# A change to a kernel

A Trainium2 kernel in raw Bass. Each change is traced through the code before it is run; then its result is given, and at the end why.

## The inputs

From the reference program:

~~~python
kernel_name = 'mk_prb_d1_jaxref_r8_7fb352'
~~~

The reference program's inputs, by name, type and shape:

~~~text
L0_attn_x: float32 [4, 1024, 128]
L0_attn_ln1_w: float32 [128]
L0_attn_ln1_b: float32 [128]
L0_attn_wqkv_w: float32 [128, 384]
L0_attn_wg_w: float32 [128, 128]
L0_attn_wo_w: float32 [128, 128]
L0_attn_gn_w: float32 [2]
L0_attn_gn_b: float32 [2]
L0_attn_ln2_w: float32 [128]
L0_attn_ln2_b: float32 [128]
L0_attn_w1_w: float32 [128, 128]
L0_attn_w1_b: float32 [128]
L0_attn_w2_w: float32 [128, 128]
L0_attn_w2_b: float32 [128]
L0_ffn_Wfc_s: float32 [128, 512]
L0_ffn_bfc_s: float32 [512]
L0_ffn_Wproj_s: float32 [512, 128]
L0_ffn_bproj_s: float32 [128]
L0_ffn_Wr: float32 [128, 8]
L0_ffn_Wfc: float32 [8, 128, 512]
L0_ffn_bfc: float32 [8, 512]
L0_ffn_Wproj: float32 [8, 512, 128]
L0_ffn_bproj: float32 [8, 128]
~~~

## The kernel

This version passes the check below. Parts that the changes do not touch are left out, as marked.

~~~python
from contextlib import ExitStack
import numpy as np
import concourse.bass as bass
from concourse import mybir
ALU = mybir.AluOpType
ACT = mybir.ActivationFunctionType
AX = mybir.AxisListType
F32 = mybir.dt.float32
F16 = mybir.dt.float16
I32 = mybir.dt.int32
P = 128
B, S, D = 4, 1024, 128
TILES = B * S // P
GROUPS = TILES // 4
TB = S // P
NH, HD, ROT = 2, 64, 32
E, HID = 8, 512
HC = HID // P
EPS = 1e-5
SW = 2 * P
RT = 2 * B * S // SW + E
BLOCKS = RT // 2
NBH = B * NH
XS = 4096.0
TOP = 14
# ... lines 26 to 36 left out
    both = lambda a: np.stack([a * scale, a / scale], 1)
# ... lines 38 to 40 left out
    row = np.arange(P)
# ... lines 42 to 58 left out
def pipeline(eng, outer, inner, stages):
    longest = max(lag for lag, _ in stages)
    filled = (longest + 1) // inner + 1
    def step(o, i):
        for lag, fn in stages:
            oo, ii = o + (i - lag) // inner, (i - lag) % inner
            if not isinstance(oo, int) or 0 <= oo < outer:
                fn(oo, ii)
# ... lines 67 to 77 left out
    for i in range(longest):
        step(outer, i)
def written_out(outer, inner, stages):
    for step in range(outer * inner + max(lag for lag, _ in stages)):
        for lag, fn in stages:
            if 0 <= step - lag < outer * inner:
                fn((step - lag) // inner, (step - lag) % inner)
def groups(stages):
    written_out(1, GROUPS, [(lag, lambda o, i, fn=fn: fn(i)) for lag, fn in stages])
def by_group(fn):
    return lambda b, u: fn(2 * b + u - (TB - 2)) if u >= TB - 2 else None
def by_sequence(fn):
    return lambda b, u: fn(b) if u == TB - 1 else None
def wait(eng, sem, n):
    if not isinstance(n, int) or n > 0:
        eng.wait_ge(sem, n)
def build(nc, a, const, cols, out):
    with ExitStack() as ctx:
        def sb(name, shape, dt=F32):
            return ctx.enter_context(nc.sbuf_tensor(name, shape, dt))
        def sem(name):
            return ctx.enter_context(nc.semaphore(name))
        bank = [ctx.enter_context(nc.psum_tensor(f"bank{i}", [P, 512], F32)) for i in range(2)]
        pairs = [ctx.enter_context(nc.psum_tensor(f"bank{n}_{n + 1}", [P, 2, 512], F32)) for n in (2, 4)]
        pair = pairs[0]
        bank += [m[:, j, :] for m in pairs for j in range(2)]
        bank += [ctx.enter_context(nc.psum_tensor(f"bank{i}", [P, 512], F32)) for i in range(6, 8)]
        slots_x = nc.dram_tensor("slots_x", (RT * SW, D), F32, kind="Internal").ap()
        slots_y = nc.dram_tensor("slots_y", (RT * SW, D), F32, kind="Internal").ap()
        cst = sb("cst", [P, const.shape[1]])
        C = {k: cst[:, lo:hi] for k, (lo, hi) in cols.items()}
# ... lines 109 to 115 left out
        wo, w1, w2 = sb("wo", [P, D]), sb("w1", [P, D]), sb("w2", [P, D])
# ... lines 117 to 132 left out
        N_ROWS = 41
        x_all = sb("x_all", [P, TILES, D])
        xn_all = sb("xn_all", [P, TILES, D])
        xnT = sb("xnT", [P, TILES * P])
        hT = sb("hT", [P, TILES * P])
        gate_all = sb("gate_all", [P, TILES * P])
        y2_all = gate_all[:, :].rearrange("p (t d) -> p t d", d=D)
        ret_all = sb("ret_all", [P, TILES * P])
        stats = sb("stats", [P, GROUPS, 4, 6])
        mv = sb("mv", [P, GROUPS, 4, 2])
# ... lines 143 to 157 left out
        qk = work[:, 1024:3072].rearrange("p (r n) -> p r n", r=8)
        rt1_r, rt2_r = sb("rt1", [P, 2, 2, NH, ROT]), sb("rt2", [P, 2, 2, NH, ROT])
        qkT = [m[:, j * 256:(j + 1) * 256] for m in (work[:, 3072:4096], tr[:, :, :].rearrange("p r n -> p (r n)")) for j in range(4)]
        vd = hr[:, :, :, :].rearrange("p r u n -> p (r u) n")
        stm = wproj[:, 3072:4096].rearrange("p (r h n) -> p r h n", r=4, h=NH)
        rs = sb("rs", [P, 4, D])
        yg = sb("yg", [P, 4, 2, D])
        ob = wfc[:, 3072:4096].rearrange("p (r u n) -> p r u n", r=2, u=4)
        lg = sb("lg", [P, TILES, E])
        oh1, oh2 = sb("oh1", [P, TILES, E]), sb("oh2", [P, TILES, E])
        spare = ret_all[:, :]
        ta, tb = (spare[:, j * 256:(j + 1) * 256].rearrange("p (t e) -> p t e", e=E) for j in range(2))
        m1, m2, im = sb("m1", [P, TILES]), sb("m2", [P, TILES]), sb("im", [P, TILES])
        dd, g1, g2 = sb("dd", [P, TILES]), sb("g1", [P, TILES]), sb("g2", [P, TILES])
        tot, cum, posn = (spare[:, j * 256:(j + 1) * 256].rearrange("p (e t) -> p e t", e=E) for j in range(2, 5))
        cnt, pad, endp, adj = (sb(n, [P, E]) for n in ("cnt", "pad", "endp", "adj"))
        cnti = sb("cnti", [P, E], I32)
        idx1, idx2 = sb("idx1", [P, TILES], I32), sb("idx2", [P, TILES], I32)
        ended = ret_all[0:1, 1280:1280 + RT * E].rearrange("p (j e) -> p j e", e=E)
        tile_e = sb("tile_e", [1, RT])
        off_w, off_b, off_y = (sb(n, [1, RT], I32) for n in ("off_w", "off_b", "off_y"))
        gst, gmv = sb("gst", [P, B, 2, 6]), sb("gmv", [P, B, 2])
        gdev, gsq, gnm, gva, gvb, gna, gnc = (sb(n, [P, B]) for n in ("gdev", "gsq", "gnm", "gva", "gvb", "gna", "gnc"))
        yn_r = wproj[:, 2048:3072].rearrange("p (r n) -> p r n", r=2)
        yT, zT, aT = (wfc[:, j * 1024:(j + 1) * 1024].rearrange("p (r n) -> p r n", r=2) for j in range(3))
        names = """x_in2 x_in3 x_in4 x_in5 x_in6 x_in7
            tables_in cst_in vec_in win_in wr_in wshared_in wexp_in watt_in zero_in x_in0 x_in1 zeroed pre_pe pre_act ve_ready r_ready
            xn_done tr_ready xnt_done ht_done lg_ready link_v link_p mask_ready rank_ready dd_ready ex_ready idx_ready off_ready scattered
            fc_ready gs_done proj_ready acc_done xs_in0 xs_in1 xt_ready xt_copied h_ready hs_copied ht2_ready hb_done gelu_done y_ready
            ys_done st_done0 st_done1 roped qkt_ready st_ready state_ready o_ready gath0 gath1 gath2 gath3 combined gsum_ready
            gtot_ready gmean_ready gsq_ready gtot2_ready gve_ready gr_ready gac_ready mish_exp rsq sp_passed stats_landed st1 ag1 st2 ag2
            bias_done rot_parts part_sums xy_done yn_done tg_ready wo_ready ve2_ready r2_ready z0_done t2_ready m1_ready m2_ready fin_ready
            out_done0 out_done1 clamped const drained0 drained1 drained2 drained4 drained5 drained6 drained7 g_kept g_ready gna_ready
            mish_steps gst_done trh_ready r2n_ready h0_done raw_done temps_free amax_ready amaxt_ready arow_ready abc_ready scale_ready high_done low_done split_done xh_done xl_done
            qkv_ready rs_zero yt_done""".split()
        s = {n: sem(n) for n in names}
        block = ctx.enter_context(nc.Block())
        x_d = a["L0_attn_x"].rearrange("b (t p) d -> p (b t) d", p=P)
        out_d = out.rearrange("b (t p) d -> p (b t) d", p=P)
        one_row = lambda v: v.rearrange("(o n) -> o n", o=1)
        @block.sync
        def _(sp):
            def sp_wait(sem, n):
                wait(sp, sem, n)
                if not isinstance(n, int):
                    sp.sem_inc(s["sp_passed"], 1)
            def load_x(k):
                sp.dma_start(x_all[:, 4 * k:4 * k + 4, :], x_d[:, 4 * k:4 * k + 4, :]).then_inc(s[f"x_in{k}"], 16)
            load_x(0)
            late = cols["ropec"][0]
            sp.dma_start(cst[:, 0:late], const[:, 0:late]).then_inc(s["cst_in"], 16)
            for k in range(1, GROUPS):
                load_x(k)
            for i, v in enumerate((a["L0_attn_ln1_w"], a["L0_attn_ln1_b"], a["L0_attn_ln2_w"], a["L0_attn_ln2_b"], a["L0_attn_w1_b"])):
                sp.dma_start(rows[R_L1W + i:R_L1W + i + 1, :], one_row(v)).then_inc(s["vec_in"], 16)
            sp.dma_start(rows[R_FC:R_FC + E * HC, :], a["L0_ffn_bfc"].rearrange("e (c p) -> (e c) p", p=P)).then_inc(s["vec_in"], 16)
            sp.dma_start(rows[R_FCS:R_FCS + HC, :], a["L0_ffn_bfc_s"].rearrange("(c p) -> c p", p=P)).then_inc(s["vec_in"], 16)
            sp.dma_start(out_rows[0:1, :], one_row(a["L0_attn_w2_b"])).then_inc(s["vec_in"], 16)
            sp.dma_start(out_rows[1:2, :], one_row(a["L0_ffn_bproj_s"])).then_inc(s["vec_in"], 16)
            sp.dma_start(gn_rows[:, 0:1], a["L0_attn_gn_w"].rearrange("(n o) -> n o", o=1)).then_inc(s["vec_in"], 16)
            sp.dma_start(gn_rows[:, 1:2], a["L0_attn_gn_b"].rearrange("(n o) -> n o", o=1)).then_inc(s["vec_in"], 16)
            sp.dma_start(wr[:, :], a["L0_ffn_Wr"]).then_inc(s["wr_in"], 16)
            sp.dma_start(wfc_s[:, :], a["L0_ffn_Wfc_s"]).then_inc(s["wshared_in"], 16)
            sp.dma_start(wproj_s[:, :, :], a["L0_ffn_Wproj_s"].rearrange("(c p) d -> p c d", p=P)).then_inc(s["wshared_in"], 16)
            sp.dma_start(wg[:, :], a["L0_attn_wg_w"]).then_inc(s["wshared_in"], 16)
            sp.wait_ge(s["zero_in"], 1)
            sp.dma_start(slots_x.rearrange("(p q n) d -> p q (n d)", p=P, n=2), zeros[:, :].unsqueeze(1).broadcast_to([P, RT * SW // P // 2, 256])).then_inc(s["zeroed"], 16)
            sp.dma_start(wproj[:, :].rearrange("p (e c d) -> p e c d", e=E, c=HC), a["L0_ffn_Wproj"].rearrange("e (c p) d -> p e c d", p=P)).then_inc(s["watt_in"], 16)
            sp.wait_ge(s["temps_free"], 1)
            sp.dma_start(wfc32.rearrange("p (e n) -> p e n", e=E), a["L0_ffn_Wfc"].rearrange("e p n -> p e n")).then_inc(s["wexp_in"], 16)
            sp.dma_start(bproj[:, :], one_row(a["L0_ffn_bproj"].rearrange("e d -> (e d)")).broadcast_to([P, E * D])).then_inc(s["watt_in"], 16)
            for h in range(NH):
                sp.dma_start(w_in[:, :].rearrange("p (s h d) -> p s h d", s=3, h=NH)[:, :, h, :],
                             a["L0_attn_wqkv_w"].rearrange("p (h s d) -> p s h d", h=NH, s=3)[:, :, h, :]).then_inc(s["win_in"], 16)
            sp.dma_start(cst[:, late:], const[:, late:]).then_inc(s["tables_in"], 16)
            for w, v in ((wo, "wo"), (w1, "w1"), (w2, "w2")):
                sp.dma_start(w[:, :], a[f"L0_attn_{v}_w"]).then_inc(s["watt_in"], 16)
            def load_slots(o, i):
                read, n, q = 2 * o + i - 1, 16 * o, 2 * o + i
                sp_wait(s["xt_ready"], read)
                sp_wait(s[f"xs_in{i}"], n)
                sp.dma_start(xin[:, i, :, :], slots_x.rearrange("(q u p) d -> q p u d", u=4, p=P)[bass.ds(q, 1)].rearrange("q p u d -> p (q u) d")).then_inc(s[f"xs_in{i}"], 16)
            def store_slots(o, i):
                done, n, q = 4 * o + 2 * i + 2, 16 * o, 2 * o + i
                sp_wait(s["ys_done"], done)
                sp_wait(s[f"st_done{i}"], n)
                sp.dma_start(slots_y.rearrange("(q u p) d -> q p u d", u=4, p=P)[bass.ds(q, 1)].rearrange("q p u d -> p (q u) d"), ys[:, i, :, :]).then_inc(s[f"st_done{i}"], 16)
            sp.wait_ge(s["scattered"], 16 * 2 * TILES)
            sp.wait_ge(s["proj_ready"], GROUPS)
            pipeline(sp, BLOCKS // 2, 2, [(0, load_slots), (3, store_slots)])
            def store_out(o, i):
                done, n, t = 2 * o + i + 1, 16 * o, 8 * o + 4 * i
                sp_wait(s["fin_ready"], done)
                sp_wait(s[f"out_done{i}"], n)
                sp.dma_start(out_d[:, bass.ds(t, 4), :], ob[:, i, :, :]).then_inc(s[f"out_done{i}"], 16)
            pipeline(sp, B, 2, [(0, store_out)])
            sp.wait_ge(s["out_done0"], 16 * B)
            sp.wait_ge(s["out_done1"], 16 * B)
        @block.tensor
        def _(pe):
# ... lines 258 to 260 left out
            pe.matmul(bank[6][:, 0:D], ones[0:2, 0:P], out_rows[:, :], start=True, stop=True)
            pe.matmul(bank[6][:, D:D + 2], C["heads"][0:NH, :], gn_rows[:, :], start=True, stop=True).then_inc(s["pre_pe"], 1)
            pe.wait_ge(s["wr_in"], 16)
            def p1_transpose(k):
                i = k % 2
                pe.wait_ge(s["xn_done"], k + 1)
                wait(pe, s["xnt_done"], k - 1)
                for u in range(4):
                    last = pe.transpose(bank[i][:, u * P:(u + 1) * P], xn_all[:, 4 * k + u, :], ident)
                last.then_inc(s["tr_ready"], 1)
            def p1_transpose_h(k):
                pe.wait_ge(s["h0_done"], k + 1)
                wait(pe, s["ht_done"], k)
                for u in range(4):
                    last = pe.transpose(bank[5][:, u * P:(u + 1) * P], hr[:, k % 2, u, :], ident)
                last.then_inc(s["trh_ready"], 1)
            def p1_logits(k):
                pe.wait_ge(s["xnt_done"], k + 1)
                for u in range(4):
                    at = 4 * k + u
                    last = pe.matmul(bank[4][:, at * E:(at + 1) * E], xnT[:, at * P:(at + 1) * P], wr[:, :], start=True, stop=True)
                last.then_inc(s["lg_ready"], 1)
            groups([(0, p1_transpose), (1, p1_logits)])
            def ranks():
                pe.wait_ge(s["mask_ready"], 1)
                pe.matmul(bank[6][:, 256:512], C["before"], ta[:, :, :].rearrange("p t e -> p (t e)"), start=True, stop=True)
                pe.matmul(bank[6][:, 0:256], ones[:, 0:P], ta[:, :, :].rearrange("p t e -> p (t e)"), start=True, stop=True).then_inc(s["rank_ready"], 1)
            def fc(k):
                for c in range(HC):
                    wait(pe, s["gs_done"], HC * (k - 1) + c + 1)
                    pe.matmul(bank[c][:, :], wfc_s[:, c * P:(c + 1) * P], xnT[:, k * 512:(k + 1) * 512], start=True, stop=True).then_inc(s["fc_ready"], 1)
            def gate_mm(k):
                pe.wait_ge(s["ht_done"], k + 1)
                wait(pe, s["clamped"], k)
                pe.matmul(bank[4][:, :], wg[:, :], hT[:, k * 512:(k + 1) * 512], start=True, stop=True).then_inc(s["g_ready"], 1)
            def proj(k):
                pe.wait_ge(s["gs_done"], HC * (k + 1))
                wait(pe, s["acc_done"], k)
                for u in range(4):
                    for c in range(HC):
                        last = pe.matmul(bank[7][:, u * P:(u + 1) * P], gs[:, k % 2, c, u * P:(u + 1) * P], wproj_s[:, c, :], start=(c == 0), stop=(c == HC - 1))
                last.then_inc(s["proj_ready"], 1)
            def largest(k):
                if k == 1:
                    pe.wait_ge(s["amax_ready"], 1)
                    pe.transpose(bank[6][0:1, 0:P], amax[:, :], ident).then_inc(s["amaxt_ready"], 1)
                if k == 2:
                    pe.wait_ge(s["arow_ready"], 1)
                    pe.matmul(bank[6][:, 0:1], ones[0:1, 0:P], amax_row[:, :], start=True, stop=True).then_inc(s["abc_ready"], 1)
            ranks()
            pe.wait_ge(s["wshared_in"], 48)
# ... lines 312 to 316 left out
            def expert(o, i):
                return pe.value_load(off_w[0:1, bass.ds(4 * o + i, 1)], min_val=0, max_val=(E - 1) * HID)
            def x_transpose(o, i):
                if i % 2 == 0:
                    pe.wait_ge(s[f"xs_in{i // 2}"], 16 * (o + 1))
                    wait(pe, s["xl_done"], 2 * o + i // 2 - 1)
                    for v in range(4):
                        last = pe.transpose(bank[i // 2][:, v * P:(v + 1) * P], xin[:, i // 2, v, :], ident)
                    last.then_inc(s["xt_ready"], 1)
            def up(o, i):
                e = expert(o, i)
                if i % 2 == 0:
                    pe.wait_ge(s["xl_done"], 2 * o + i // 2 + 1)
                wait(pe, s["hb_done"], 4 * o + i - 1)
                for c in range(HC):
                    to = pairs[i % 2][:, :, :].rearrange("p b n -> p (b n)")[:, c * SW:(c + 1) * SW]
                    for j, (w, x) in enumerate(((0, xh), (0, xl), (1, xh))):
                        last = pe.matmul(to, wfc16[:, w, bass.ds(e + c * P, P)], x[:, i // 2, i % 2 * SW:(i % 2 + 1) * SW], start=(j == 0), stop=(j == 2))
                last.then_inc(s["h_ready"], 1)
            def down(o, i):
                k = 4 * o + i
                e = expert(o, i)
                pe.wait_ge(s["gelu_done"], k + 1)
                wait(pe, s["ys_done"], k - 1)
                for v in range(2):
                    for c in range(HC):
                        last = pe.matmul(bank[6 + i % 2][:, v * P:(v + 1) * P], hb[i % 4][:, c * SW + v * P:c * SW + (v + 1) * P], wproj[:, bass.ds(e + c * D, D)],
                                         start=(c == 0), stop=(c == HC - 1))
                last.then_inc(s["y_ready"], 1)
# ... lines 346 to 349 left out
            used = dict.fromkeys(range(8), 0)
            def take(n):
                if n >= 6 and used[n] == 0:
                    pe.wait_ge(s["ys_done"], RT)
                wait(pe, s[f"drained{n}"], used[n])
                used[n] += 1
            def project(b, u):
                k = TB * b + u
                take(0)
                pe.matmul(bank[0][:, 0:384], hT[:, k * P:(k + 1) * P], w_in[:, :], start=True, stop=True).then_inc(s["qkv_ready"], 1)
            def qk_transpose(b, u):
                k = TB * b + u
                pe.wait_ge(s["roped"], k + 1)
                take(1)
                for j in range(2):
                    last = pe.transpose(bank[1][:, j * P:(j + 1) * P], qk[:, u % 8, j * P:(j + 1) * P], ident)
                last.then_inc(s["qkt_ready"], 1)
            def scores(b, u):
                k = TB * b + u
                pe.wait_ge(s["drained1"], k + 1)
                take(2)
                for h in range(NH):
                    hp = slice(h * HD, (h + 1) * HD)
                    last = pe.matmul(pair[:, h, 0:P], qkT[u][hp, P:2 * P], qkT[u][hp, 0:P], start=True, stop=True)
                last.then_inc(s["st_ready"], 1)
                pe.wait_ge(s["drained0"], k + 1)
                take(4)
                pe.matmul(bank[4][:, 0:D], qk[:, u % 8, P:2 * P], vd[:, u % 8, :], start=(u == 0), stop=True, skip_group_check=True).then_inc(s["state_ready"], 1)
            def outputs(b, u):
                k = TB * b + u
                pe.wait_ge(s["drained2"], k + 1)
                wait(pe, s["drained4"], k)
                take(5)
                if u > 0:
                    pe.matmul(bank[5][:, 0:P], rs[:, (u - 1) % 4, :], qkT[u][:, 0:P], start=True, stop=False, skip_group_check=True)
                for h in range(NH):
                    hp = slice(h * HD, (h + 1) * HD)
                    last = pe.matmul(bank[5][hp, 0:P], vd[:, u % 8, hp], stm[:, u % 4, h, :], start=(u == 0), stop=True, skip_group_check=True)
                last.then_inc(s["o_ready"], 1)
            def norm_sum(b, src, ready, done):
                pe.wait_ge(s[ready], b + 1)
                take(6)
                pe.matmul(bank[6][:, 0:1], C["head"], src(b), start=True, stop=True).then_inc(s[done], 1)
            def wo_mm(k):
                pe.wait_ge(s["yt_done"], k + 1)
                take(6)
                for v in range(4):
                    last = pe.matmul(bank[6][:, v * P:(v + 1) * P], yT[:, k % 2, v * P:(v + 1) * P], wo[:, :], start=True, stop=True)
                last.then_inc(s["wo_ready"], 1)
            def z_transpose(k):
                pe.wait_ge(s["z0_done"], k + 1)
                take(6)
                for v in range(4):
                    last = pe.transpose(bank[6][:, v * P:(v + 1) * P], xr[:, k % 2, v, :], ident)
                last.then_inc(s["t2_ready"], 1)
            def w1_mm(k):
                pe.wait_ge(s["drained6"], 6 * (k // 2) + 5 + k % 2)
                take(7)
                pe.matmul(bank[7][:, :], w1[:, :], zT[:, k % 2, :], start=True, stop=True).then_inc(s["m1_ready"], 1)
            def w2_mm(k):
                take(7)
                for v in range(4):
                    last = pe.matmul(bank[7][:, v * P:(v + 1) * P], aT[:, k % 2, v * P:(v + 1) * P], w2[:, :], start=True, stop=True)
                last.then_inc(s["m2_ready"], 1)
            written_out(B, TB, [(8, by_sequence(lambda b: norm_sum(b, lambda b: gmv[:, b, 0:1], "gsum_ready", "gtot_ready"))),
                                (9, by_sequence(lambda b: norm_sum(b, lambda b: gsq[:, b:b + 1], "gsq_ready", "gtot2_ready"))),
                                (13, by_group(wo_mm)), (15, by_group(z_transpose)), (16, by_group(w1_mm)), (18, by_group(w2_mm)),
                                (0, project), (3, qk_transpose), (6, outputs), (4, scores)])
        @block.scalar
        def _(act):
            act.wait_ge(s["pre_pe"], 1)
            act.activation(vec[:, 0:N_ROWS], bank[5][:, 0:N_ROWS], ACT.Copy)
            act.activation(out_bias[:, :], bank[6][:, 0:D], ACT.Copy)
            act.activation(gn[:, :], bank[6][:, D:D + 2], ACT.Copy).then_inc(s["pre_act"], 1)
            act.wait_ge(s["pre_act"], 1)
            def p1_copy(k):
                act.wait_ge(s["tr_ready"], k + 1)
                act.activation(xnT[:, k * 512:(k + 1) * 512], bank[k % 2][:, :], ACT.Copy).then_inc(s["xnt_done"], 1)
            def p1_copy_h(k):
                act.wait_ge(s["trh_ready"], k + 1)
                act.activation(hT[:, k * 512:(k + 1) * 512], bank[5][:, :], ACT.Identity, bias=vec[:, R_L1B:R_L1B + 1], scale=vec[:, R_L1W:R_L1W + 1]).then_inc(s["ht_done"], 1)
            def p1_second(k):
                act.wait_ge(s["xn_done"], k + 1)
                act.wait_ge(s["r2n_ready"], 1)
                wait(act, s["trh_ready"], k - 1)
                for u in range(4):
                    last = act.activation(hr[:, k % 2, u, :], xn_all[:, 4 * k + u, :], ACT.Identity, scale=rb[:, k, u:u + 1])
                last.then_inc(s["h0_done"], 1)
# ... lines 438 to 440 left out
            def shared_gelu(k):
                wait(act, s["proj_ready"], k - 1)
                for c in range(HC):
                    act.wait_ge(s["fc_ready"], HC * k + c + 1)
                    act.activation(gs[:, k % 2, c, :], bank[c][:, :], ACT.Gelu_apprx_tanh, bias=vec[:, R_FCS + c:R_FCS + c + 1]).then_inc(s["gs_done"], 1)
            def high_part(k):
                if k >= 4:
                    part = slice((k - 4) * 1024, (k - 3) * 1024)
                    act.wait_ge(s["scale_ready"], 1)
                    act.activation(wfc16[:, 0, part], wfc32[:, part], ACT.Identity, scale=scale[:, 0:1]).then_inc(s["high_done"], 1)
            groups([(0, p1_second), (0, shared_gelu), (0, p1_copy_h), (0, high_part)])
            act.wait_ge(s["clamped"], GROUPS)
            act.activation(xnT[:, :], xnT[:, :], ACT.Exp).then_inc(s["mish_exp"], 1)
            act.wait_ge(s["proj_ready"], GROUPS)
            def x_high(o, i):
                if i % 2 == 0:
                    act.wait_ge(s["xt_ready"], 2 * o + i // 2 + 1)
                    wait(act, s["h_ready"], 4 * o + i - 2)
                    act.activation(xh[:, i // 2, :], bank[i // 2][:, :], ACT.Copy, scale=XS).then_inc(s["xh_done"], 1)
            def gelu(o, i):
                act.wait_ge(s["hb_done"], 4 * o + i + 1)
                act.activation(hb[i % 4], hb[i % 4], ACT.Gelu_apprx_tanh, scale=gelu_scale[:, 0:1]).then_inc(s["gelu_done"], 1)
            pipeline(act, RT // 4, 4, [(0, x_high), (2, gelu)])
            act.wait_ge(s["rs_zero"], 1)
            act.wait_ge(s["tables_in"], 16)
            def qkv_copy(b, u):
                k = TB * b + u
                act.wait_ge(s["qkv_ready"], k + 1)
                wait(act, s["roped"], k - 3)
                act.activation(raw[:, u % 4, :], bank[0][:, 0:256], ACT.Copy).then_inc(s["raw_done"], 1)
                wait(act, s["o_ready"], k - 7)
                for h in range(NH):
                    hp = slice(h * HD, (h + 1) * HD)
                    last = act.activation(vd[:, u, hp], bank[0][:, 256 + h * HD:256 + (h + 1) * HD], ACT.Identity, scale=deck[:, u, h:h + 1])
                last.then_inc(s["drained0"], 1)
            def kt_copy(b, u):
                k = TB * b + u
                act.wait_ge(s["qkt_ready"], k + 1)
                wait(act, s["o_ready"], k - 7)
                if k == 4:
                    act.wait_ge(s["mish_steps"], 8 * GROUPS + 1)
                act.activation(qkT[u], bank[1][:, 0:256], ACT.Copy).then_inc(s["drained1"], 1)
            def r_copy(b, u):
                k = TB * b + u
                act.wait_ge(s["state_ready"], k + 1)
                wait(act, s["o_ready"], k - 2)
                for h in range(NH):
                    hp = slice(h * HD, (h + 1) * HD)
                    last = act.activation(rs[hp, u % 4, hp], bank[4][hp, hp], ACT.Copy)
                last.then_inc(s["drained4"], 1)
            def yn(k):
                act.wait_ge(s["gac_ready"], k // 2 + 1)
                wait(act, s["yt_done"], k - 1)
                act.activation(yn_r[:, k % 2, :], ret_all[:, k * 512:(k + 1) * 512], ACT.Identity,
                               bias=gnc[:, k // 2:k // 2 + 1], scale=gna[:, k // 2:k // 2 + 1]).then_inc(s["yn_done"], 1)
            def z_copy(k):
                act.wait_ge(s["t2_ready"], k + 1)
                wait(act, s["m1_ready"], k - 1)
                act.activation(zT[:, k % 2, :], bank[6][:, :], ACT.Identity, bias=vec[:, R_L2B:R_L2B + 1], scale=vec[:, R_L2W:R_L2W + 1]).then_inc(s["drained6"], 1)
            def ffn_gelu(k):
                act.wait_ge(s["m1_ready"], k + 1)
                wait(act, s["m2_ready"], k - 1)
                act.activation(aT[:, k % 2, :], bank[7][:, :], ACT.Gelu, bias=vec[:, R_W1B:R_W1B + 1]).then_inc(s["drained7"], 1)
            written_out(B, TB, [(12, by_group(yn)), (0, qkv_copy), (3, kt_copy), (4, r_copy), (15, by_group(z_copy)), (16, by_group(ffn_gelu))])
        @block.gpsimd
        def _(pool):
            pool.memset(zeros[:, :], 0.0).then_inc(s["zero_in"], 1)
            pool.memset(rs[:, :, :], 0.0).then_inc(s["rs_zero"], 1)
            pool.wait_ge(s["cst_in"], 16)
            chain = [0]
            def link(ins):
                chain[0] += 1
                ins.then_inc(s["link_p"], 1)
                pool.wait_ge(s["link_p"], chain[0])
            def rsqrt(k):
                pool.wait_ge(s["ve_ready"], k + 1)
                pool.tensor_tensor(ra[:, k, :], ve[:, k, :], C["mhalf"][:, 0:4], ALU.pow).then_inc(s["r_ready"], 1)
            groups([(0, rsqrt)])
            pool.wait_ge(s["r_ready"], GROUPS)
            flat = lambda m: m[:, :, :].rearrange("p k u -> p (k u)")
            link(pool.tensor_tensor(rb[:, :, :], mv[:, :, :, 1], ra[:, :, :], ALU.mult))
            link(pool.tensor_tensor(flat(rb), flat(rb), flat(ra), ALU.mult))
            link(pool.tensor_tensor(flat(rc), flat(rb), C["eps"], ALU.add))
            pool.tensor_tensor(flat(rb), flat(rc), C["mhalf"], ALU.pow).then_inc(s["r2n_ready"], 1)
            pool.wait_ge(s["idx_ready"], 1)
            pool.wait_ge(s["zeroed"], 16)
            for idx in (idx1, idx2):
                if idx is idx2:
                    pool.wait_ge(s["idx_ready"], 2)
                for t in range(TILES):
                    pool.indirect_dma_start(out=slots_x, out_offset=bass.IndirectOffsetOnAxis(ap=idx[:, t:t + 1], axis=0),
                                            in_=xn_all[:, t, :], in_offset=None).then_inc(s["scattered"], 16)
            def norms_after(t):
                b = t // TB - 2
                if t % TB == 1 and 0 <= b < B:
                    pool.wait_ge(s["gve_ready"], b + 1)
                    pool.tensor_tensor(gvb[:, b:b + 1], gva[:, b:b + 1], C["mhalf"][:, 0:1], ALU.pow).then_inc(s["gr_ready"], 1)
                if t % TB in (4, 5) and 0 <= b < B:
                    k = 2 * b + t % TB - 4
                    pool.wait_ge(s["ve2_ready"], k + 1)
                    pool.tensor_tensor(ra[:, k % 2, :], ve[:, k % 2, :], C["mhalf"][:, 0:4], ALU.pow).then_inc(s["r2_ready"], 1)
                    pool.wait_ge(s["combined"], 4 * k + 4)
                    x4 = x_all[:, 4 * k:4 * k + 4, :]
                    pool.tensor_tensor(x4, x4, y2_all[:, 4 * k:4 * k + 4, :], ALU.add).then_inc(s["xy_done"], 1)
            for i in range(2):
                pool.wait_ge(s[f"st_done{i}"], 16 * BLOCKS // 2)
            for t in range(TILES + 3 * TB):
                norms_after(t)
                if t < TILES:
                    if t >= 4:
                        pool.wait_ge(s["combined"], t - 3)
                    for j, idx in enumerate((idx1, idx2)):
                        pool.indirect_dma_start(out=yg[:, t % 4, j, :], out_offset=None, in_=slots_y,
                                                in_offset=bass.IndirectOffsetOnAxis(ap=idx[:, t:t + 1], axis=0)).then_inc(s[f"gath{t % 4}"], 16)
        @block.vector
        def _(dve):
            chain = [0]
            def link(ins):
                chain[0] += 1
                ins.then_inc(s["link_v"], 1)
                dve.wait_ge(s["link_v"], chain[0])
            def moments(x4, i, k, stat, aggr, ready):
                for u in range(4):
                    last = dve.bn_stats(stats[:, i, u, :], x4(u))
                last.then_inc(s[stat], 1)
                dve.wait_ge(s[stat], k + 1)
                for u in range(4):
                    last = dve.bn_aggr(mv[:, i, u, :], stats[:, i, u, :])
                last.then_inc(s[aggr], 1)
                dve.wait_ge(s[aggr], k + 1)
                dve.tensor_scalar(ve[:, i, :], mv[:, i, :, 1], EPS, None, ALU.add).then_inc(s[ready], 1)
            def p1_moments(k):
                dve.wait_ge(s[f"x_in{k}"], 16)
                moments(lambda u: x_all[:, 4 * k + u, :], k, k, "st1", "ag1", "ve_ready")
            def p1_norm(k):
                dve.wait_ge(s["r_ready"], k + 1)
                for u in range(4):
                    last = dve.tensor_scalar(xn_all[:, 4 * k + u, :], x_all[:, 4 * k + u, :], mv[:, k, u, 0:1], ra[:, k, u:u + 1], ALU.subtract, ALU.mult)
                last.then_inc(s["xn_done"], 1)
            groups([(0, p1_moments), (2, p1_norm)])
            em8 = C["em8"].unsqueeze(1).broadcast_to([P, TILES, E])
            wide = lambda m: m[:, :].unsqueeze(2).broadcast_to([P, TILES, E])
            by_e = lambda m: m.rearrange("p t e -> p e t")
            dve.wait_ge(s["lg_ready"], GROUPS)
            link(dve.tensor_copy(lg[:, :, :].rearrange("p t e -> p (t e)"), bank[4][:, 0:256]))
            for m, oh in ((m1, oh1), (m2, oh2)):
# ... lines 587 to 592 left out
                if m is m1:
                    link(dve.scalar_tensor_tensor(tb[:, :, :], oh[:, :, :], -3e38, lg[:, :, :], ALU.mult, ALU.add))
            dve.tensor_tensor(ta[:, :, :], oh1[:, :, :], oh2[:, :, :], ALU.add).then_inc(s["mask_ready"], 1)
            dve.tensor_tensor(dd[:, :], m2[:, :], m1[:, :], ALU.subtract).then_inc(s["dd_ready"], 1)
            dve.wait_ge(s["rank_ready"], 1)
            link(dve.tensor_copy(tot[:, :, :], by_e(bank[6][:, 0:256].rearrange("p (t e) -> p t e", e=E))))
            flat = lambda m: m[:, :, :].rearrange("p e t -> p (e t)")
            link(dve.tensor_tensor_scan(flat(cum), C["ones"], flat(tot), 0.0, ALU.mult, ALU.add))
            link(dve.tensor_copy(cnt[:, :], cum[:, :, TILES - 1]))
# ... lines 602 to 630 left out
            def acc(k):
                x4 = x_all[:, 4 * k:4 * k + 4, :]
                dve.wait_ge(s["proj_ready"], k + 1)
                dve.tensor_tensor(x4, x4, bank[7][:, :].rearrange("p (t d) -> p t d", t=4), ALU.add).then_inc(s["acc_done"], 1)
                dve.wait_ge(s["acc_done"], k + 1)
                dve.tensor_tensor(x4, x4, out_bias[:, :].unsqueeze(1).broadcast_to([P, 4, D]), ALU.add).then_inc(s["bias_done"], 1)
            def gate_out(k):
                dve.wait_ge(s["g_ready"], k + 1)
                dve.tensor_copy(gate_all[:, k * 512:(k + 1) * 512], bank[4][:, :]).then_inc(s["g_kept"], 1)
                dve.tensor_scalar(xnT[:, k * 512:(k + 1) * 512], bank[4][:, :], 20.0, None, ALU.min).then_inc(s["clamped"], 1)
            def scale_steps(k):
                if k == 0:
                    dve.wait_ge(s["wexp_in"], 16)
                    dve.tensor_reduce(amax[:, :], wfc32, AX.X, ALU.max, apply_absolute_value=True).then_inc(s["amax_ready"], 1)
                if k == 1:
                    dve.wait_ge(s["amaxt_ready"], 1)
# ... lines 647 to 666 left out
            def x_low(o, i):
                if i % 2 == 0:
                    dve.wait_ge(s["xh_done"], 2 * o + i // 2 + 1)
                    dve.scalar_tensor_tensor(xl[:, i // 2, :], bank[i // 2][:, :], XS, xh[:, i // 2, :], ALU.mult, ALU.subtract).then_inc(s["xl_done"], 1)
            def add_bias(o, i):
                k = 4 * o + i
                e = dve.value_load(off_b[0:1, bass.ds(k, 1)], min_val=0, max_val=(E - 1) * HC)
                dve.wait_ge(s["h_ready"], k + 1)
                wait(dve, s["y_ready"], k - 3)
                c4 = lambda m: m.rearrange("p (c n) -> p c n", c=HC)
                dve.tensor_tensor(c4(hb[i % 4]), c4(pairs[i % 2][:, :, :].rearrange("p b n -> p (b n)")),
                                  bias16[:, bass.ds(e, HC)].unsqueeze(2).broadcast_to([P, HC, SW]), ALU.add).then_inc(s["hb_done"], 1)
            def y_out(o, i):
                k = 4 * o + i
                e = dve.value_load(off_y[0:1, bass.ds(k, 1)], min_val=0, max_val=(E - 1) * D)
                dve.wait_ge(s["y_ready"], k + 1)
                if i % 2 == 0:
                    wait(dve, s[f"st_done{i // 2}"], 16 * o)
                dve.tensor_tensor(ys[:, i // 2, i % 2 * 2:i % 2 * 2 + 2, :], bank[6 + i % 2][:, 0:SW].rearrange("p (v d) -> p v d", v=2),
                                  bproj[:, bass.ds(e, D)].unsqueeze(1).broadcast_to([P, 2, D]), ALU.add).then_inc(s["ys_done"], 1)
            def mish(o, i):
                if isinstance(o, int) and o < RT // 4 - GROUPS:
                    return
                k = o - (RT // 4 - GROUPS)
                n, g, r = xnT[:, bass.ds(512 * k, 512)], gate_all[:, bass.ds(512 * k, 512)], tr[:, 0, :]
                for j in (2 * i, 2 * i + 1):
                    part = tr[:, 0, (j - 2) % 4 * P:((j - 2) % 4 + 1) * P]
                    f = (
                        lambda: dve.scalar_tensor_tensor(n, n, 2.0, n, ALU.add, ALU.mult),
                        lambda: dve.tensor_scalar(r, n, 2.0, None, ALU.add),
                        *[lambda: dve.reciprocal(part, part)] * 4,
                        lambda: dve.tensor_tensor(n, n, r, ALU.mult),
                        lambda: dve.tensor_tensor(g, g, n, ALU.mult),
                    )[j]
                    dve.wait_ge(s["mish_steps"], 8 * k + j + 1)
                    f().then_inc(s["mish_steps"], 1)
            dve.wait_ge(s["mish_exp"], 1)
            dve.sem_inc(s["mish_steps"], 1)
            dve.wait_ge(s["watt_in"], 16 * 5)
            pipeline(dve, RT // 4, 4, [(0, x_low), (2, add_bias), (4, y_out), (0, mish)])
            def rope(b, u):
                k = TB * b + u
                dve.wait_ge(s["raw_done"], k + 1)
                wait(dve, s["state_ready"], k - 7)
                src = raw[:, u % 4, 0:256].rearrange("p (s h d) -> p s h d", s=2, h=NH)
                dst = qk[:, u % 8, :].rearrange("p (s h d) -> p s h d", s=2, h=NH)
                rt1, rt2 = rt1_r[:, u % 2], rt2_r[:, u % 2]
                wait(dve, s["roped"], k - 1)
                over = lambda m, n: m.unsqueeze(2).broadcast_to([P, 2, NH, n])
                dve.tensor_tensor(rt1[:, :, :, :], src[:, :, :, 0:ROT], over(ropec[:, u, :, :], ROT), ALU.mult)
                dve.tensor_tensor(rt2[:, :, :, 0::2], src[:, :, :, 1:ROT:2], over(ropes[:, u, :, 0::2], ROT // 2), ALU.mult)
                dve.tensor_tensor(rt2[:, :, :, 1::2], src[:, :, :, 0:ROT:2], over(ropes[:, u, :, 1::2], ROT // 2), ALU.mult).then_inc(s["rot_parts"], 1)
                dve.tensor_copy(dst[:, :, :, ROT:HD], src[:, :, :, ROT:HD])
                dve.wait_ge(s["rot_parts"], k + 1)
                dve.tensor_tensor(dst[:, :, :, 0:ROT], rt1[:, :, :, :], rt2[:, :, :, :], ALU.add).then_inc(s["roped"], 1)
            def mask(b, u):
                k = TB * b + u
                dve.wait_ge(s["st_ready"], k + 1)
                wait(dve, s["o_ready"], k - 3)
                dve.tensor_tensor(stm[:, u % 4, :, :], pair[:, :, 0:P],
                                  C["causal"].unsqueeze(1).broadcast_to([P, NH, P]), ALU.mult).then_inc(s["drained2"], 1)
            def ret_out(b, u):
                k = TB * b + u
                dve.wait_ge(s["o_ready"], k + 1)
                dve.tensor_tensor(ret_all[:, k * P:(k + 1) * P], bank[5][:, 0:P], decq[:, u, :], ALU.mult).then_inc(s["drained5"], 1)
            def combine(b, u):
                k = TB * b + u
                dve.wait_ge(s[f"gath{u % 4}"], 32 * (2 * b + u // 4 + 1))
                x1 = x_all[:, bass.ds(k, 1), :].rearrange("p t d -> p (t d)")
                for j, g in enumerate((g1, g2)):
                    dve.scalar_tensor_tensor(x1, yg[:, u % 4, j, :], g[:, bass.ds(k, 1)], x1, ALU.mult, ALU.add).then_inc(s["part_sums" if j == 0 else "combined"], 1)
                    if j == 0:
                        dve.wait_ge(s["part_sums"], k + 1)
            def norm_moments(b, u):
                if u % 4 == 3:
                    g = 2 * b + u // 4
                    dve.wait_ge(s["drained5"], 4 * g + 4)
                    dve.bn_stats(gst[:, b, u // 4, :], ret_all[:, g * 512:(g + 1) * 512]).then_inc(s["gst_done"], 1)
                if u == TB - 1:
                    dve.wait_ge(s["gst_done"], 2 * b + 2)
                    dve.bn_aggr(gmv[:, b, :], gst[:, b, :, :]).then_inc(s["gsum_ready"], 1)
            def norm_mean(b):
                dve.wait_ge(s["gtot_ready"], b + 1)
                dve.tensor_scalar(gnm[:, b:b + 1], bank[6][:, 0:1], -1.0 / HD, None, ALU.mult).then_inc(s["gmean_ready"], 1)
                dve.wait_ge(s["gmean_ready"], b + 1)
                dve.sem_inc(s["drained6"], 1)
                link(dve.tensor_tensor(gdev[:, b:b + 1], gmv[:, b, 0:1], gnm[:, b:b + 1], ALU.add))
                dve.scalar_tensor_tensor(gsq[:, b:b + 1], gdev[:, b:b + 1], gdev[:, b:b + 1], gmv[:, b, 1:2], ALU.mult, ALU.add).then_inc(s["gsq_ready"], 1)
            def norm_var(b):
                dve.wait_ge(s["gtot2_ready"], b + 1)
                dve.tensor_scalar(gva[:, b:b + 1], bank[6][:, 0:1], 1.0 / HD, EPS, ALU.mult, ALU.add).then_inc(s["gve_ready"], 1)
                dve.wait_ge(s["gve_ready"], b + 1)
                dve.sem_inc(s["drained6"], 1)
            def norm_scale(b):
                dve.wait_ge(s["gr_ready"], b + 1)
                dve.tensor_tensor(gna[:, b:b + 1], gvb[:, b:b + 1], gn[:, 0:1], ALU.mult).then_inc(s["gna_ready"], 1)
                dve.wait_ge(s["gna_ready"], b + 1)
                dve.scalar_tensor_tensor(gnc[:, b:b + 1], gnm[:, b:b + 1], gna[:, b:b + 1], gn[:, 1:2], ALU.mult, ALU.add).then_inc(s["gac_ready"], 1)
            def y_mul(k):
                dve.wait_ge(s["yn_done"], k + 1)
                wait(dve, s["wo_ready"], k - 1)
                dve.tensor_tensor(yT[:, k % 2, :], yn_r[:, k % 2, :], gate_all[:, k * 512:(k + 1) * 512], ALU.mult).then_inc(s["yt_done"], 1)
            def y2(k):
                y4 = y2_all[:, 4 * k:4 * k + 4, :]
                dve.wait_ge(s["wo_ready"], k + 1)
                dve.tensor_tensor(y4, bank[6][:, :].rearrange("p (t d) -> p t d", t=4), xn_all[:, 4 * k:4 * k + 4, :], ALU.add).then_inc(s["drained6"], 1)
                dve.wait_ge(s["drained6"], 6 * (k // 2) + 3 + k % 2)
                moments(lambda v: y2_all[:, 4 * k + v, :], k % 2, k, "st2", "ag2", "ve2_ready")
            def z0(k):
                dve.wait_ge(s["r2_ready"], k + 1)
                for v in range(4):
                    last = dve.tensor_scalar(xr[:, k % 2, v, :], y2_all[:, 4 * k + v, :], mv[:, k % 2, v, 0:1], ra[:, k % 2, v:v + 1], ALU.subtract, ALU.mult)
                last.then_inc(s["z0_done"], 1)
            def final(k):
                dve.wait_ge(s["m2_ready"], k + 1)
                wait(dve, s[f"out_done{k % 2}"], 16 * (k // 2))
                dve.wait_ge(s["xy_done"], k + 1)
                dve.tensor_tensor(ob[:, k % 2, :, :], bank[7][:, :].rearrange("p (t d) -> p t d", t=4), x_all[:, 4 * k:4 * k + 4, :], ALU.add).then_inc(s["fin_ready"], 1)
                dve.wait_ge(s["fin_ready"], k + 1)
                dve.sem_inc(s["drained7"], 1)
            dve.wait_ge(s["tables_in"], 16)
            written_out(B, TB, [(1, rope), (5, mask), (7, ret_out), (7, norm_moments), (4, combine),
                                (8, by_sequence(norm_mean)), (9, by_sequence(norm_var)), (10, by_sequence(norm_scale)),
                                (12, by_group(y_mul)), (13, by_group(y2)), (14, by_group(z0)), (18, by_group(final))])
_INS = ["L0_attn_x", "L0_attn_ln1_w", "L0_attn_ln1_b", "L0_attn_wqkv_w", "L0_attn_wg_w", "L0_attn_wo_w", "L0_attn_gn_w", "L0_attn_gn_b",
        "L0_attn_ln2_w", "L0_attn_ln2_b", "L0_attn_w1_w", "L0_attn_w1_b", "L0_attn_w2_w", "L0_attn_w2_b", "L0_ffn_Wfc_s", "L0_ffn_bfc_s",
        "L0_ffn_Wproj_s", "L0_ffn_bproj_s", "L0_ffn_Wr", "L0_ffn_Wfc", "L0_ffn_bfc", "L0_ffn_Wproj", "L0_ffn_bproj"]
def kernel(**inputs):
    import concourse.bacc as bacc
    from concourse.bass_utils import run_bass_kernel_spmd
    nc = bacc.Bacc("TRN2", target_bir_lowering=False, num_devices=1)
    arrays, args = {}, {}
    for name in _INS:
        arrays[name] = np.ascontiguousarray(inputs[name])
        args[name] = nc.dram_tensor(name, arrays[name].shape, F32, kind="ExternalInput").ap()
    parts, cols, at = constants(), {}, 0
    for name, v in parts.items():
        cols[name] = (at, at + v.shape[1])
        at += v.shape[1]
    arrays["const"] = np.ascontiguousarray(np.concatenate(list(parts.values()), axis=1).astype(np.float32))
    const = nc.dram_tensor("const", arrays["const"].shape, F32, kind="ExternalInput").ap()
    out = nc.dram_tensor("out", (B, S, D), F32, kind="ExternalOutput").ap()
    build(nc, args, const, cols, out)
    return run_bass_kernel_spmd(nc, [arrays], core_ids=[0]).results[0]["out"]
~~~

## The check

Each version is built for the chip and then run in the instruction-level simulator with its race detector on. The run must end, and the outputs must be finite and agree with the reference within bounds. A version can fail by a data race, a semaphore race, a deadlock, NaN or inf, wrong values, a read of memory that it has not written, or a refusal by the build. The simulator fills memory that was never written with NaN and refuses most reads of bytes that still belong to an earlier tile.

## Change 1, to the kernel above

~~~diff
--- before.py
+++ after.py
@@ -187,7 +187,7 @@
             ys_done st_done0 st_done1 roped qkt_ready st_ready state_ready o_ready gath0 gath1 gath2 gath3 combined gsum_ready
             gtot_ready gmean_ready gsq_ready gtot2_ready gve_ready gr_ready gac_ready mish_exp rsq sp_passed stats_landed st1 ag1 st2 ag2
             bias_done rot_parts part_sums xy_done yn_done tg_ready wo_ready ve2_ready r2_ready z0_done t2_ready m1_ready m2_ready fin_ready
-            out_done0 out_done1 clamped const drained0 drained1 drained2 drained4 drained5 drained6 drained7 g_kept g_ready gna_ready
+            out_done0 out_done1 clamped const drained0 drained1 drained2 drained3 drained4 drained5 drained6 drained7 g_kept g_ready gna_ready
             mish_steps gst_done trh_ready r2n_ready h0_done raw_done temps_free amax_ready amaxt_ready arow_ready abc_ready scale_ready high_done low_done split_done xh_done xl_done
             qkv_ready rs_zero yt_done""".split()
         s = {n: sem(n) for n in names}
@@ -370,7 +370,7 @@
                 take(2)
                 for h in range(NH):
                     hp = slice(h * HD, (h + 1) * HD)
-                    last = pe.matmul(pair[:, h, 0:P], qkT[u][hp, P:2 * P], qkT[u][hp, 0:P], start=True, stop=True)
+                    last = pe.matmul(bank[2][:, h * P:(h + 1) * P], qkT[u][hp, P:2 * P], qkT[u][hp, 0:P], start=True, stop=True)
                 last.then_inc(s["st_ready"], 1)
                 pe.wait_ge(s["drained0"], k + 1)
                 take(4)
@@ -407,14 +407,15 @@
                 take(7)
                 pe.matmul(bank[7][:, :], w1[:, :], zT[:, k % 2, :], start=True, stop=True).then_inc(s["m1_ready"], 1)
             def w2_mm(k):
-                take(7)
+                pe.wait_ge(s["drained7"], k + 1)
+                take(3)
                 for v in range(4):
-                    last = pe.matmul(bank[7][:, v * P:(v + 1) * P], aT[:, k % 2, v * P:(v + 1) * P], w2[:, :], start=True, stop=True)
+                    last = pe.matmul(bank[3][:, v * P:(v + 1) * P], aT[:, k % 2, v * P:(v + 1) * P], w2[:, :], start=True, stop=True)
                 last.then_inc(s["m2_ready"], 1)
-            written_out(B, TB, [(8, by_sequence(lambda b: norm_sum(b, lambda b: gmv[:, b, 0:1], "gsum_ready", "gtot_ready"))),
-                                (9, by_sequence(lambda b: norm_sum(b, lambda b: gsq[:, b:b + 1], "gsq_ready", "gtot2_ready"))),
-                                (13, by_group(wo_mm)), (15, by_group(z_transpose)), (16, by_group(w1_mm)), (18, by_group(w2_mm)),
-                                (0, project), (3, qk_transpose), (6, outputs), (4, scores)])
+            written_out(B, TB, [(0, project), (3, qk_transpose), (6, outputs), (4, scores),
+                                (8, by_sequence(lambda b: norm_sum(b, lambda b: gmv[:, b, 0:1], "gsum_ready", "gtot_ready"))),
+                                (10, by_sequence(lambda b: norm_sum(b, lambda b: gsq[:, b:b + 1], "gsq_ready", "gtot2_ready"))),
+                                (15, by_group(wo_mm)), (19, by_group(z_transpose)), (20, by_group(w1_mm)), (21, by_group(w2_mm))])
         @block.scalar
         def _(act):
             act.wait_ge(s["pre_pe"], 1)
@@ -501,7 +502,7 @@
                 act.wait_ge(s["m1_ready"], k + 1)
                 wait(act, s["m2_ready"], k - 1)
                 act.activation(aT[:, k % 2, :], bank[7][:, :], ACT.Gelu, bias=vec[:, R_W1B:R_W1B + 1]).then_inc(s["drained7"], 1)
-            written_out(B, TB, [(12, by_group(yn)), (0, qkv_copy), (3, kt_copy), (4, r_copy), (15, by_group(z_copy)), (16, by_group(ffn_gelu))])
+            written_out(B, TB, [(0, qkv_copy), (3, kt_copy), (4, r_copy), (13, by_group(yn)), (19, by_group(z_copy)), (20, by_group(ffn_gelu))])
         @block.gpsimd
         def _(pool):
             pool.memset(zeros[:, :], 0.0).then_inc(s["zero_in"], 1)
@@ -531,12 +532,12 @@
                     pool.indirect_dma_start(out=slots_x, out_offset=bass.IndirectOffsetOnAxis(ap=idx[:, t:t + 1], axis=0),
                                             in_=xn_all[:, t, :], in_offset=None).then_inc(s["scattered"], 16)
             def norms_after(t):
-                b = t // TB - 2
-                if t % TB == 1 and 0 <= b < B:
+                if t % TB == 2 and 0 <= t // TB - 2 < B:
+                    b = t // TB - 2
                     pool.wait_ge(s["gve_ready"], b + 1)
                     pool.tensor_tensor(gvb[:, b:b + 1], gva[:, b:b + 1], C["mhalf"][:, 0:1], ALU.pow).then_inc(s["gr_ready"], 1)
-                if t % TB in (4, 5) and 0 <= b < B:
-                    k = 2 * b + t % TB - 4
+                if (t + 1) % TB in (0, 1) and 0 <= (t + 1) // TB - 3 < B:
+                    k = 2 * ((t + 1) // TB - 3) + (t + 1) % TB
                     pool.wait_ge(s["ve2_ready"], k + 1)
                     pool.tensor_tensor(ra[:, k % 2, :], ve[:, k % 2, :], C["mhalf"][:, 0:4], ALU.pow).then_inc(s["r2_ready"], 1)
                     pool.wait_ge(s["combined"], 4 * k + 4)
@@ -544,7 +545,7 @@
                     pool.tensor_tensor(x4, x4, y2_all[:, 4 * k:4 * k + 4, :], ALU.add).then_inc(s["xy_done"], 1)
             for i in range(2):
                 pool.wait_ge(s[f"st_done{i}"], 16 * BLOCKS // 2)
-            for t in range(TILES + 3 * TB):
+            for t in range(TILES + 3 * TB + 1):
                 norms_after(t)
                 if t < TILES:
                     if t >= 4:
@@ -723,7 +724,7 @@
                 k = TB * b + u
                 dve.wait_ge(s["st_ready"], k + 1)
                 wait(dve, s["o_ready"], k - 3)
-                dve.tensor_tensor(stm[:, u % 4, :, :], pair[:, :, 0:P],
+                dve.tensor_tensor(stm[:, u % 4, :, :], bank[2][:, 0:2 * P].rearrange("p (h n) -> p h n", h=NH),
                                   C["causal"].unsqueeze(1).broadcast_to([P, NH, P]), ALU.mult).then_inc(s["drained2"], 1)
             def ret_out(b, u):
                 k = TB * b + u
@@ -781,13 +782,13 @@
                 dve.wait_ge(s["m2_ready"], k + 1)
                 wait(dve, s[f"out_done{k % 2}"], 16 * (k // 2))
                 dve.wait_ge(s["xy_done"], k + 1)
-                dve.tensor_tensor(ob[:, k % 2, :, :], bank[7][:, :].rearrange("p (t d) -> p t d", t=4), x_all[:, 4 * k:4 * k + 4, :], ALU.add).then_inc(s["fin_ready"], 1)
+                dve.tensor_tensor(ob[:, k % 2, :, :], bank[3][:, :].rearrange("p (t d) -> p t d", t=4), x_all[:, 4 * k:4 * k + 4, :], ALU.add).then_inc(s["fin_ready"], 1)
                 dve.wait_ge(s["fin_ready"], k + 1)
-                dve.sem_inc(s["drained7"], 1)
+                dve.sem_inc(s["drained3"], 1)
             dve.wait_ge(s["tables_in"], 16)
             written_out(B, TB, [(1, rope), (5, mask), (7, ret_out), (7, norm_moments), (4, combine),
-                                (8, by_sequence(norm_mean)), (9, by_sequence(norm_var)), (10, by_sequence(norm_scale)),
-                                (12, by_group(y_mul)), (13, by_group(y2)), (14, by_group(z0)), (18, by_group(final))])
+                                (9, by_sequence(norm_mean)), (11, by_sequence(norm_var)), (12, by_sequence(norm_scale)),
+                                (14, by_group(y_mul)), (16, by_group(y2)), (18, by_group(z0)), (22, by_group(final))])
 _INS = ["L0_attn_x", "L0_attn_ln1_w", "L0_attn_ln1_b", "L0_attn_wqkv_w", "L0_attn_wg_w", "L0_attn_wo_w", "L0_attn_gn_w", "L0_attn_gn_b",
         "L0_attn_ln2_w", "L0_attn_ln2_b", "L0_attn_w1_w", "L0_attn_w1_b", "L0_attn_w2_w", "L0_attn_w2_b", "L0_ffn_Wfc_s", "L0_ffn_bfc_s",
         "L0_ffn_Wproj_s", "L0_ffn_bproj_s", "L0_ffn_Wr", "L0_ffn_Wfc", "L0_ffn_bfc", "L0_ffn_Wproj", "L0_ffn_bproj"]
~~~

### Trace

1. The hunks in order.
 - Names: adds semaphore `drained3`.
 - `scores`: the output moves from `pair[:, h, 0:P]` (banks 2 and 3) to `bank[2][:, h * P:(h + 1) * P]`.
 - `w2_mm`: waits `drained7`, takes and writes bank 3 instead of 7.
 - PE list: main stages first; norm sums at 8 and 10, wo 15, z 19, w1 20, w2 21.
 - ACT list: yn 13, z_copy 19, ffn_gelu 20.
 - Pool: `norms_after` triggers move; the range grows by one.
 - `mask`: reads `bank[2][:, 0:2 * P]`.
 - `final`: reads bank 3, increments `drained3`.
 - DVE list: norm stages 9, 11, 12; y_mul 14, y2 16, z0 18, final 22.

2. Numbers. TILES=32, TB=8, GROUPS=8, B=4. A group k=2b fires at step 8b+6+lag, k=2b+1 at 8b+7+lag, a sequence at 8b+7+lag. PE for b=0: norm1 at 15, norm2 at 17, wo at 21 and 22, z at 25 and 26, w1 at 26 and 27, w2 at 27 and 28. For b=1, norm1 is at 23 and norm2 at 25, ahead of z(0).

3. Does the bank-6 count survive this interleaving? The takes run norm1(0)=1, norm2(0)=2, wo0=3, wo1=4, norm1(1)=5, norm2(1)=6, z0=7, z1=8, wo2=9, wo3=10. Each `take(6)` waits for all earlier drains, so the increments from DVE and ACT stay in one sequence. `y2` waits `6 * (k // 2) + 3 + k % 2`: 3, 4, 9, 10, then 15, 16, 21, 22 for k=4 to 7. These equal the actual positions of its own drains.

4. Is `w1_mm` too early? For k=0 it waits `drained6` at 5, but z_copy(0) is drain 7. In step 26 PE runs z_transpose(1) first, whose take waits for 7, so z_copy(0) has landed. For k=1 the wait is 6 while z_copy(1) is drain 8. `take(7)` there waits `drained7` at 1, from ffn_gelu(0), which ACT issues in step 26 after z_copy(1). The PSUM page of the Trainium skill calls the ScalarE queue strict FIFO. The same pattern holds at k=2 (z take 13) and k=3. In the last sequence no later norms intervene, and 23 and 24 are exact. `zT` is therefore written before each read.

5. Can PE and DVE block each other? z_transpose(0), step 25, needs drain 6, norm_var(1), on DVE at step 26.
 - Before that DVE runs rope(25), mask(21), ret_out(19) and combine(22).
 - They need project(25), scores(21) and outputs(19), all on PE in step 25 ahead of z; norm2(1) is also ahead.
 - ACT step 25 runs qkv_copy(25) before z_copy(0), so raw arrives.
 - combine(22) needs gather 22, and Pool before it needs only norms up to t=18 and combined 19.
 - norm1(1), step 23, needs y2(1) at DVE step 23, fed by wo(1) at step 22.
 No cycle appears.

6. Pool triggers. `gve_ready` is waited at t=18 (norm_var(0) at DVE 18), and norm_scale is at 19. For k=0, t=23 and y2(0) is at 22; for k=1, t=24 and y2(1) is at 23; z0 is at 24 and 25. The last is t=48 for k=7, inside range(57). Gather 23 needs combine(19), at DVE step 23. This closes.

7. Buffer reuse. xr slot 0 is rewritten by z0(2) at step 32. It waits r2_ready 3, hence ve2 3, hence wo_ready 3, and wo(2) took bank 6 after drain 8, beyond both transposes. `aT` is kept by `wait(act, s["m2_ready"], k - 1)`, `zT` by m1_ready. mv, ve and ra slots turn over eight steps later, behind z0 on DVE.

8. Bank 3. w2(0) takes with count 0. The latest earlier readers were `add_bias` reads; PE `down` waited gelu_done through RT, which follows every hb_done. `drained7` now counts only ffn_gelu, so k+1 is the right threshold for w2 and used[7] for w1. final's operands are one PSUM input and one SBUF input, which is legal.

9. Bank 2 against other engines. `take(2)` waits for mask(k-1) and `mask` waits st_ready, incremented on the second matmul. Head 1's `start=True` clears bits over the bank, but head 0 is already a closed group and its data stays. Values would therefore be right if the writes did not overlap in time.

10. Do the two head writes overlap? `qkT[u][hp, P:2 * P]` has K=64: partitions 0 to 63 for h=0 and 64 to 127 for h=1. These are different row tiles, issued back to back with no wait between. Each output covers all 128 partitions, first columns 0:128 and then 128:256 of the same bank 2. The TensorE page states that matmuls of different row groups run concurrently in the array, starting about 4 ns apart. The PSUM page states that different row tiles may not access one bank at the same time, that software must order them, and that two such writes into one bank and quadrant raise a collision, with disjoint columns no protection among engines. The old code sent each head to its own bank, so this pair of writes was safe there; the change removes exactly that separation.

11. Does anything close it? PE program order is the only relation. In-order start and completion of matmuls does not keep the two streams apart. `drained1`, `drained2` and `drained0` waits stand before or after the pair, never inside it. `outputs` writes bank 5 by partition halves with K=128, a different and permitted case. The suspicion stays open, and it would first be met at scores for k=0, step 4, whichever way the late stages run.

12. Weighing. The rescheduled norms, bank 3, Pool triggers and semaphore counts all close. The one fault is the pair of different-row-tile writes into bank 2, unordered by any semaphore, met on the first tile. The remaining doubt is whether the detector models conflicts inside TensorE; without that the values would come out right. The forecast is a PSUM bank conflict, reported as a data race.

Verdict before the run: it fails with a data race (chance of passing: 42 in 100).

### Result

The version failed with a data race.

~~~text
PsumBankConflict: PSUM bank conflict (core 0): PE WRITE(bank2_3) and the earlier PE WRITE(bank2_3) both use PSUM bank 2, partitions 0-31, and nothing orders them: the earlier instruction is PE instruction #1161 and engine PE is only synchronized with PE instructions through #1157. PSUM collision: two Tensor Engine matmuls from different row tiles (stationary operands at SBUF partitions 0 and 64, tiling mode 64x128) write the same PSUM bank quadrant (partitions 0-127 and 0-127) without ordering. The PE array runs different row tiles of one tiling mode concurrently; on trn2 this is NRT error 1004 (PSUM_COLLISION) at 4 or more fp32 columns per matmul and silently wrong sums at 1-2 columns.
Prior Instruction I-2038 :  PE Matmult wait:S[drained1]>=1 out=[dt.float32@bank2_3_set:[[1024, 128], [1, 128]]] in=[dt.float32@work_set+3072:[[4096, 64], [1, 128]], dt.float32@work_set+3200:[[4096, 64], [1, 128]]] start_tensor_calc=True stop_tensor_calc=True tile_size=(64, 128) tile_position=(0, 0) 
Current Instruction I-2039 :  PE Matmult out=[dt.float32@bank2_3_set+128:[[1024, 128], [1, 128]]] in=[dt.float32@work_set+265216:[[4096, 64], [1, 128]], dt.float32@work_set+265344:[[4096, 64], [1, 128]]] start_tensor_calc=True stop_tensor_calc=True tile_size=(64, 128) tile_position=(64, 0)  update:S[st_ready]++1
~~~

## Trying a fix

Step 10 found it. The message's I-2038 and I-2039 are its head 0 and head 1 matmuls, at row tiles 0 and 64, into bank 2. The repair counts head 0's completion and makes PE wait for `k + 1` before issuing head 1, so bank 3 stays free.

~~~diff
--- before.py
+++ after.py
@@ -190,5 +190,5 @@
             out_done0 out_done1 clamped const drained0 drained1 drained2 drained3 drained4 drained5 drained6 drained7 g_kept g_ready gna_ready
             mish_steps gst_done trh_ready r2n_ready h0_done raw_done temps_free amax_ready amaxt_ready arow_ready abc_ready scale_ready high_done low_done split_done xh_done xl_done
-            qkv_ready rs_zero yt_done""".split()
+            qkv_ready rs_zero yt_done st_half""".split()
         s = {n: sem(n) for n in names}
         block = ctx.enter_context(nc.Block())
@@ -372,4 +372,7 @@
                     hp = slice(h * HD, (h + 1) * HD)
                     last = pe.matmul(bank[2][:, h * P:(h + 1) * P], qkT[u][hp, P:2 * P], qkT[u][hp, 0:P], start=True, stop=True)
+                    if h == 0:
+                        last.then_inc(s["st_half"], 1)
+                        pe.wait_ge(s["st_half"], k + 1)
                 last.then_inc(s["st_ready"], 1)
                 pe.wait_ge(s["drained0"], k + 1)
~~~

Head 0 is the only instruction that increments `st_half`, once per tile, so the wait for `k + 1` is exact and cannot block PE on another engine. `st_ready` still comes from head 1, now after head 0. One more semaphore is needed, a small risk. The larger one is a hidden fault in the rescheduled stages, which this first-tile stop left unrun; their `drained6`, `drained7` and Pool counts close on a recount. Chance of passing: 87 in 100.

The patched version passed the check.

The patched version passed, not run on a chip. That confirms the PE wait cures the fault. `w2_mm` keeps bank 3; what goes is the overlap of the two head matmuls, on all 32 tiles. Bank 1, columns 256:384, looks free for head 1, but DVE would then read bank 1 too, so `qk_transpose` would also have to wait for `drained2`. Head 1 would have to wait for the `kt_copy` of tile k + 1, whose transpose PE issues before `scores` of tile k; no run tried that. The rescheduled stages passed together, so no hunk of them is proven alone.

## Why change 1 failed

The deciding rule is on the PSUM page of the Trainium skill: different row tiles may not access one bank at the same time, and software has to order them; TensorE issue order is not enough. Before the change `pair[:, h, 0:P]` protected these lines, with head 0 in bank 2 and head 1 in bank 3. A chip would raise the error too, since each matmul writes 128 fp32 columns and the page measured the collision from four.

The trace in hindsight. The forecast was right, although 42 in 100 left much room for a pass. Steps 10 and 11 decided it, and both hold. The recounts hold too: `take(6)` positions 3, 4, 9, 10, 15, 16, 21, 22 for `y2`; z takes 7, 8 and 13; Pool's last trigger at t=48 inside `range(57)`. Step 12's doubt whether the detector models conflicts inside TensorE is settled: it does. The failing run stopped at the scores of k=0, before the late stages; the patched version ran them to the end and agreed with the reference, which bears out the result of steps 3 to 8. No deciding step rested on left-out lines.

To carry over. When a change packs the outputs of several matmuls into one PSUM bank, check the start partitions and K of their operands: matmuls from different row tiles of one tiling mode that write the same PSUM bank quadrant need separate banks, or a wait or an explicit drain between them, even if their columns are disjoint.
